# A change to a kernel

A Trainium2 kernel in raw Bass. Each change is traced through the code before it is run; then its result is given, and at the end why.

## The inputs

The reference program's inputs, by name, type and shape:

~~~text
L0_attn_hidden_states: float32 [4, 512, 512]
L0_attn_in_proj_w: float32 [2368, 512]
L0_attn_conv_w: float32 [1280, 1, 4]
L0_attn_conv_b: float32 [1280]
L0_attn_dt_bias: float32 [64]
L0_attn_A_log: float32 [64]
L0_attn_D: float32 [64]
L0_attn_norm_w: float32 [1024]
L0_attn_out_proj_w: float32 [512, 1024]
L0_ffn_SU_ug: float32 [512]
L0_ffn_SU_dp: float32 [2048]
L0_ffn_Wscale_ug: float32 [4096]
L0_ffn_Wscale_dp: float32 [512]
L0_ffn_W_up: float32 [2048, 512]
L0_ffn_W_gate: float32 [2048, 512]
L0_ffn_W_down: float32 [512, 2048]
~~~

## The kernel

This version passes the check below. Parts that the changes do not touch are left out, as marked.

~~~python
from contextlib import ExitStack
import math
import numpy as np
import concourse.bass as bass
from concourse import mybir
F32 = mybir.dt.float32
F32R = mybir.dt.float32r
ALU = mybir.AluOpType
ACT = mybir.ActivationFunctionType
P = 128
BATCH, SEQ, HID = 4, 512, 512
TOK = BATCH * SEQ
NT = TOK // P
KH = HID // P
FF = 2048
CH = 256
NC = FF // CH
FB = FF // P
G = TOK // 512
TPG = 512 // P
INTER, STATE, HEADS, HDIM = 1024, 128, 64, 16
NB = INTER // P
HPB = P // HDIM
NIN = 2 * NB + 3
BI_B, BI_C, BI_DT = 2 * NB, 2 * NB + 1, 2 * NB + 2
NCK = SEQ // P
EPS = 1e-5
C_H, C_I4, C_I2, C_END = 0, P, P + 4 * P, P + 4 * P + HEADS
_c = np.cumsum([0, KH, FB, 1, 1, NB, 40, 10, NB, HID]).tolist()
P_SUG, P_SUD, P_ALOG, P_DTB, P_D, P_CW, P_CB, P_NW, P_WDP, P_END = _c
PASSES = ((0, 0), (0, 1), (1, 0))
def wait(eng, sem, value):
    if isinstance(value, int) and value <= 0:
        return
    eng.wait_ge(sem, value)
def run(steps):
    for _ in steps:
        pass
class Chain:
    def __init__(self, eng, sem, base=0):
        self.eng, self.sem, self.n, self.base = eng, sem, 0, base
    def done(self, ins):
        self.n += 1
        ins.then_inc(self.sem, 1)
    def sync(self):
        wait(self.eng, self.sem, self.base + self.n)
    def step(self, ins):
        self.done(ins)
        self.sync()
def program(nc, x, wug, wsc, wdn, win, wout, cst, par, out):
    ug_s = nc.dram_tensor("ug_split", [NC, P, 2 * KH * 2 * CH], F32, kind="Internal").ap()
    dn_s = nc.dram_tensor("dn_split", [NC, P, 2 * 2 * HID], F32, kind="Internal").ap()
    in_s = nc.dram_tensor("in_split", [NIN + 1, P, 2 * HID], F32, kind="Internal").ap()
    out_s = nc.dram_tensor("out_split", [NB, P, 2 * HID], F32, kind="Internal").ap()
    with ExitStack() as ctx:
        res = ctx.enter_context(nc.sbuf_tensor("res", [P, NT, HID], F32))
        cs = ctx.enter_context(nc.sbuf_tensor("cs", [P, C_END], F32))
        pr = ctx.enter_context(nc.sbuf_tensor("pr", [P, P_END], F32))
        sug = ctx.enter_context(nc.sbuf_tensor("sug", [P, KH], F32))
        sud = ctx.enter_context(nc.sbuf_tensor("sud", [P, FB], F32))
        acol = ctx.enter_context(nc.sbuf_tensor("acol", [P, 1], F32))
        i2r = ctx.enter_context(nc.sbuf_tensor("i2r", [P, HEADS], F32R))
        ones = ctx.enter_context(nc.sbuf_tensor("ones", [P, P], F32))
        banks = [ctx.enter_context(nc.psum_tensor(f"bank{i}", [P, 512], F32)) for i in range(8)]
# ... lines 65 to 70 left out
def store(nc, s, out):
    with ExitStack() as ctx:
        s_out = ctx.enter_context(nc.semaphore("st_out"))
        block = ctx.enter_context(nc.Block())
        @block.sync
        def _(sp):
            sp.dma_start(out.rearrange("(t p) n -> p t n", p=P), s["res"][:]).then_inc(s_out, 16)
            sp.wait_ge(s_out, 16)
def prepare(nc, s, x, wug, wdn, win, wout, cst, par, ug_s, dn_s, in_s, out_s):
    res, cs, pr, banks = s["res"], s["cs"], s["pr"], s["banks"]
    with ExitStack() as ctx:
        def sb(name, shape, dt=F32):
            return ctx.enter_context(nc.sbuf_tensor(name, shape, dt))
        def sem(name):
            return ctx.enter_context(nc.semaphore(name))
# ... lines 86 to 95 left out
        s_st = [sem("p_st0"), sem("p_st1")]
        s_c, s_bf, s_dm, s_dsc, s_dhi, s_dlo = (sem(f"p_{n}") for n in ("c", "bf", "dm", "dsc", "dhi", "dlo"))
        s_ex, s_chi, s_clo = sem("p_ex"), sem("p_chi"), sem("p_clo")
        H = cs[:, C_H:C_H + P]
        NP = 7
        STAGES = FB.bit_length() - 1
        QD = FB // 4
        block = ctx.enter_context(nc.Block())
        def stored(eng, piece):
            wait(eng, s_st[piece % 2], 16 * (piece // 2 + 1) if piece >= 0 else 0)
        def ext(i):
            return (win if i < 5 else wout), (in_s if i < 5 else out_s), (i if i < 5 else i - 5)
        def put_ext(sp, i):
            piece = NC + i
            _, dst, at = ext(i)
            sp.dma_start(dst[4 * at:4 * at + 4].rearrange("b p (h n) -> p h b n", h=2),
                         wo[:, piece % 2].bitcast(F32)).then_inc(s_st[piece % 2], 16)
        def down_stored(eng, q):
            piece = NC + NP + q
            par_ = piece % 2
            before = (piece - 2) // 2 + 1 if q < 2 else (NC + NP + 1 - par_) // 2 + 2 * (q // 2)
            wait(eng, s_st[par_], 16 * before)
        @block.sync
        def _(sp):
# ... lines 120 to 130 left out
            for i in range(NP):
# ... lines 132 to 138 left out
                if i < 2:
                    wait(sp, s_lo, KH * (NC - 1 + i))
                    sp.dma_start(ug_s[NC - 2 + i], wo[:, piece % 2].rearrange("p h k n -> p (h k n)").bitcast(F32)).then_inc(s_st[piece % 2], 16)
                else:
                    put_ext(sp, i - 2)
# ... lines 144 to 146 left out
            for q in range(QD):
                piece = NC + NP + q
                wait(sp, s_dlo, 4 * (q + 1))
                for h in range(2):
                    dst = dn_s[2 * q + h].rearrange("p (l j n) -> p l j n", l=2, j=2)
                    sp.dma_start(dst, wo[:, piece % 2, :, 2 * h:2 * h + 2, :].bitcast(F32)).then_inc(s_st[piece % 2], 16)
            sp.wait_ge(s_x, 16)
            total0 = 16 * (8 + 2 * 2)
            total1 = 16 * (7 + 2 * 2)
            sp.wait_ge(s_st[0], total0)
            sp.wait_ge(s_st[1], total1)
        @block.gpsimd
        def _(pool):
            for c in range(NC):
                wait(pool, s_raw[c % 2], 16 * (c // 2 + 1))
                wait(pool, s_t2, 2 * (c - 1))
                for n, op in enumerate((ALU.add, ALU.subtract)):
                    pool.tensor_tensor(t1[:, c % 2, n::2, :], raw[:, c % 2, 0::2, :], raw[:, c % 2, 1::2, :], op).then_inc(s_t1, 1)
        @block.tensor
        def _(pe):
            pe.wait_ge(s_par, 32)
            for c in range(NC):
                pe.wait_ge(s_t2, 2 * (c + 1))
                for k in range(KH):
                    wait(pe, s_lo, KH * (c - 2) + k + 1)
                    pe.matmul(banks[4 * (c % 2) + k][:], H, t2[:, c % 2, k, :], start=True, stop=True).then_inc(s_mm, 1)
            src = da if STAGES % 2 == 0 else db
            pe.wait_ge(s_bf, 2 * STAGES)
            for j in range(FB):
                if j < 8:
                    pe.wait_ge(s_lo, KH * (NC - 2) + j + 1)
                else:
                    pe.wait_ge(s_dsc, j - 7)
                pe.matmul(banks[j % 8][:], H, src[:, j, :], start=True, stop=True).then_inc(s_dm, 1)
        @block.scalar
        def _(act):
# ... lines 183 to 199 left out
            for j in range(FB):
# ... lines 201 to 203 left out
                act.wait_ge(s_dsc, j + 1)
                act.copy(wo[:, (NC + NP + q) % 2, 0, j % 4, :], sc[:, j % 2, :]).then_inc(s_dhi, 1)
        @block.vector
        def _(dve):
            dve.memset(s["ones"][:], 1.0).then_inc(s_c, 1)
            dve.wait_ge(s_par, 32)
            dve.tensor_scalar(s["sug"][:], pr[:, P_SUG:P_SUG + KH], 1.0 / math.sqrt(HID), None, ALU.mult).then_inc(s_c, 1)
            dve.tensor_scalar(s["sud"][:], pr[:, P_SUD:P_SUD + FB], 0.5 / math.sqrt(FF), None, ALU.mult).then_inc(s_c, 1)
            dve.tensor_copy(s["i2r"][:], cs[:, C_I2:C_I2 + HEADS]).then_inc(s_c, 1)
            dve.wait_ge(s_ex, 1)
            dve.tensor_scalar(s["acol"][:], s["acol"][:], -1.0, None, ALU.mult).then_inc(s_c, 1)
            dve.wait_ge(s_c, 5)
            def butterfly(st):
                a, b = (da, db) if st % 2 == 0 else (db, da)
                w = 1 << st
                src = a[:].rearrange("p (u t w) n -> p u t (w n)", t=2, w=w)
                dst = b[:].rearrange("p (u t w) n -> p u t (w n)", t=2, w=w)
                wait(dve, s_bf, 2 * st)
                for t, op in enumerate((ALU.add, ALU.subtract)):
                    dve.tensor_tensor(dst[:, :, t, :], src[:, :, 0, :], src[:, :, 1, :], op).then_inc(s_bf, 1)
# ... lines 224 to 257 left out
def rsqrt(eng, ch, y, v, t, scale=1.0):
    I32 = mybir.dt.int32
    ch.step(eng.tensor_scalar(v, v, scale, EPS, ALU.mult, ALU.add))
    ch.step(eng.tensor_scalar(y.bitcast(I32), v.bitcast(I32), 1, None, ALU.arith_shift_right))
    ch.done(eng.tensor_scalar(v, v, -0.5, None, ALU.mult))
    ch.sync()
    ch.step(eng.tensor_scalar(y.bitcast(I32), y.bitcast(I32), -1.0, float(0x5F3759DF), ALU.mult, ALU.add))
    for _ in range(4):
        ch.step(eng.tensor_tensor(t, y, y, ALU.mult))
        ch.step(eng.tensor_tensor(t, t, v, ALU.mult))
        ch.step(eng.scalar_tensor_tensor(y, t, 1.5, y, ALU.add, ALU.mult))
# ... lines 269 to 285 left out
def ffn(nc, s, tag, ug_s, dn_s, wsc):
    res, cs, banks = s["res"], s["cs"], s["banks"]
    with ExitStack() as ctx:
        def sb(name, shape, dt=F32):
            return ctx.enter_context(nc.sbuf_tensor(f"f{tag}_{name}", shape, dt))
        def sem(name):
            return ctx.enter_context(nc.semaphore(f"f{tag}_{name}"))
# ... lines 293 to 305 left out
        U, D, T = banks[0:4], banks[4:6], banks[6:8]
        block = ctx.enter_context(nc.Block())
        @block.sync
        def _(sp):
            def load(c, p):
                wait(sp, s_d, 16 * (c - 1))
                wait(sp, s_wu[p], 0 if isinstance(c, int) else 32)
                for dst, src, landed in ((wu[p][:].rearrange("p h k n -> p (h k n)").bitcast(F32), ug_s, s_wu),
                                         (sc[p][:], wsc, s_wu),
                                         (wd[p][:].rearrange("p h k n -> p (h k n)").bitcast(F32), dn_s, s_wd)):
                    sp.dma_start(dst, src[bass.ds(c, 1)].rearrange("c p n -> (c p) n")).then_inc(landed[p], 16)
# ... lines 317 to 322 left out
        def _(pe):
            def turn(g):
                for i in range(TPG):
                    t = TPG * g + i
                    pe.wait_ge(s_xn, t + 1)
                    wait(pe, s_xlo, t - 1)
                    for k in range(KH):
                        ins = pe.transpose(T[i % 2][:, k * P:(k + 1) * P], xn[:, i, k * P:(k + 1) * P], cs[:, C_I4:C_I4 + P])
                    ins.then_inc(s_tr, 1)
            def up(n, c2, m):
# ... lines 333 to 337 left out
                for j in range(4):
                    wait(pe, s_sil if j < 2 else s_h, 2 * n - 1 + j % 2)
                    for k in range(KH):
                        for a, b in PASSES:
# ... lines 342 to 344 left out
            def down(n, c2, m):
                g, p = m % 4, m // 4
                if g == 0:
                    pe.wait_ge(s_wd[p], 16 * c2 + 16)
                pe.wait_ge(s_lo, 2 * n + 2)
                for t in range(TPG):
                    wait(pe, s_acc, 4 * n + t - 1)
                    for j in range(2):
                        for a, b in PASSES:
                            ins = pe.matmul(D[t % 2][:], hb[:, m % 2, a, j, t * P:(t + 1) * P], wd[p][:, b, j, :],
                                            start=(j == 0 and (a, b) == PASSES[0]), stop=(j == 1 and (a, b) == PASSES[-1]))
                    ins.then_inc(s_d, 1)
            def body(c2):
                first = isinstance(c2, int)
                for m in range(8):
                    n = 8 * c2 + m
                    up(n, c2, m)
                    if first and m < 3:
                        turn(m + 1)
                    if m:
                        down(n - 1, c2, m - 1)
                    elif not first:
                        down(n - 1, c2 - 1, 7)
# ... lines 368 to 373 left out
        def _(act):
            def turn(g):
                for i in range(TPG):
                    t = TPG * g + i
                    act.wait_ge(s_tr, t + 1)
                    act.copy(xT[:, 0, :, t * P:(t + 1) * P], T[i % 2][:].rearrange("p (k n) -> p k n", k=KH)).then_inc(s_xhi, 1)
            def body(c2):
                first = isinstance(c2, int)
                for m in range(8):
                    n, p = 8 * c2 + m, m // 4
                    if m % 4 == 0:
                        act.wait_ge(s_wu[p], 32 * c2 + 32)
                    for j in range(2):
                        act.wait_ge(s_u, 4 * n + j + 1)
                        wait(act, s_h, 2 * n - 1 + j)
                        act.activation(sil[:, j, :], U[j][:], ACT.Silu, scale=sc[p][:, j:j + 1]).then_inc(s_sil, 1)
                    for j in range(2):
                        act.wait_ge(s_h, 2 * n + j + 1)
                        wait(act, s_d, 4 * n - 4)
                        act.copy(hb[:, m % 2, 0, j, :], hf[:, j, :]).then_inc(s_hi, 1)
                    if first and m < 3:
                        turn(m + 1)
# ... lines 396 to 402 left out
            def rows(g):
                def free(i):
                    wait(dve, s_tr, TPG * (g - 1) + i + 1)
                    return s_xn
                wait(dve, s_xn, TPG * g)
                run(normalize(dve, st, mv, xn, [res[:, TPG * g + i, :] for i in range(TPG)], own, free))
            def turn(g):
                for i in range(TPG):
                    t = TPG * g + i
                    dve.wait_ge(s_xhi, t + 1)
                    at = slice(t * P, (t + 1) * P)
                    dve.tensor_tensor(xT[:, 1, :, at], T[i % 2][:].rearrange("p (k n) -> p k n", k=KH),
                                      xT[:, 0, :, at].bitcast(F32), ALU.subtract).then_inc(s_xlo, 1)
            def add(n, m):
                for t in range(TPG):
                    dve.wait_ge(s_d, 4 * n + t + 1)
                    r = res[:, TPG * (m % 4) + t, :]
                    dve.tensor_tensor(r, D[t % 2][:], r, ALU.add).then_inc(s_acc, 1)
            def body(c2):
                first = isinstance(c2, int)
                for m in range(8):
                    n, p = 8 * c2 + m, m // 4
                    if first and m < 3:
                        rows(m + 1)
                    if m % 4 == 0:
                        dve.wait_ge(s_wu[p], 32 * c2 + 32)
                    for j in range(2):
                        dve.wait_ge(s_sil, 2 * n + j + 1)
                        dve.wait_ge(s_u, 4 * n + j + 3)
                        wait(dve, s_hi, 2 * n - 1 + j)
                        wait(dve, s_lo, 2 * n - 1 + j)
                        dve.scalar_tensor_tensor(hf[:, j, :], U[2 + j][:], sc[p][:, 2 + j:3 + j], sil[:, j, :],
                                                 ALU.mult, ALU.mult).then_inc(s_h, 1)
                    for j in range(2):
                        dve.wait_ge(s_hi, 2 * n + j + 1)
                        dve.tensor_tensor(hb[:, m % 2, 1, j, :], hf[:, j, :], hb[:, m % 2, 0, j, :].bitcast(F32),
                                          ALU.subtract).then_inc(s_lo, 1)
                    if first and m < 3:
                        turn(m + 1)
                    if not (first and m == 0):
                        add(n - 1, (m - 1) % 8)
# ... lines 444 to 448 left out
            add(4 * NC - 1, 7)
def mixer(nc, s, in_s, out_s):
    res, cs, pr, banks, i2r, ones = s["res"], s["cs"], s["pr"], s["banks"], s["i2r"], s["ones"]
    RING = 4
    LCONV = 2 + NB
    POOL_M = {0: (2, 3), 1: (2, 3)}
    FIRST = 5
    USES = ([("in", 0, n) for n in range(FIRST, NIN)] + [("in", 1, n) for n in range(FIRST)]
            + [("out", 0, b) for b in range(NB)])
    LEAD = [u for u in USES if u[1]]
    LAST = [u for u in USES if not u[1]]
    with ExitStack() as ctx:
        def sb(name, shape, dt=F32):
            return ctx.enter_context(nc.sbuf_tensor(f"m_{name}", shape, dt))
        def sem(name):
            return ctx.enter_context(nc.semaphore(f"ms_{name}"))
# ... lines 465 to 470 left out
        Bf, Cf = sb("Bf", [P, SEQ]), sb("Cf", [P, SEQ])
# ... lines 472 to 476 left out
        GT = sb("GT", [P, SEQ])
# ... lines 478 to 480 left out
        L = sb("L", [P, 2, 4, SEQ])
# ... lines 482 to 485 left out
        sq, ss = sb("sq", [P, SEQ]), sb("ss", [P, SEQ])
        rr = sb("rr", [P, 3 * TPG])
# ... lines 488 to 490 left out
         s_xd, s_mv, s_mp, s_Y, s_S, s_st, s_O, s_E, s_ex, s_y, s_z, s_yf, s_ss, s_yh, s_yl, s_V, s_v,
         s_op, s_fin, s_own, s_po, s_z0) = (sem(n) for n in (
             "xn tr xhi xlo in os pev raw cv xcv zs u e ln a ah eh nu dw dt as ec es dg G B D gt bt dd X xp A sc "
             "xd mv mp Y S st O E ex y z yf ss yh yl V v op fin own po z0").split())
        s_w = [sem(f"w{i}") for i in range(RING)]
        PB, A, Y, X, S, O = banks[0:2], banks[2:4], banks[4], banks[5], banks[6], banks[7]
        OUT = [PB[0], PB[1], S, O]
        I = cs[:, C_I4:C_I4 + P]
        order = [BI_DT, BI_B, BI_C] + [i for b in range(NB) for i in (NB + b, b)]
        def ck(c):
            return slice(c * P, (c + 1) * P)
        def slot(use):
            return USES.index(use) % RING
        def loaded(q, use, uses):
            count = lambda some: sum(slot(u) == slot(use) for u in some)
            return 16 * (count(LEAD) + count(USES) * q + count(uses[:uses.index(use)]) + 1)
        def used(q, use):
            what, on, n = use
            if what == "in":
                return s_in, NIN * (q + on) + n + 1
            if n < NB - 1:
                return s_os, (NB - 1) * q + n + 1
            return s_op, TPG * (q + 1)
        block = ctx.enter_context(nc.Block())
        def over_sequences(eng, ahead, body):
            ahead(0)
            body(0, USES)
            with eng.Fori(1, BATCH - 1) as q:
                body(q, USES)
            body(BATCH - 1, LAST)
        @block.sync
        def _(sp):
            def load(use):
                what, _, n = use
                src = in_s[order[n]] if what == "in" else out_s[n]
                sp.dma_start(ring[slot(use)][:].rearrange("p h n -> p (h n)").bitcast(F32), src).then_inc(s_w[slot(use)], 16)
            def ahead(q):
                for i, use in enumerate(LEAD):
                    if i >= RING:
                        wait(sp, *used(-1, LEAD[i - RING]))
                    load(use)
            def body(q, uses):
                first = isinstance(q, int) and q == 0
                for use in uses:
                    before = [(q, u) for u in uses[:uses.index(use)] if slot(u) == slot(use)]
                    before = before or [(q - 1, u) for u in USES if slot(u) == slot(use) and (u in LEAD or not first)]
                    if before:
                        wait(sp, *used(*before[-1]))
                    load(use)
            over_sequences(sp, ahead, body)
        @block.tensor
        def _(pe):
            def in_proj(q, n, value):
                at = slot(("in", int(n < FIRST), n))
                w = ring[at][:].rearrange("p h (k m) -> p h k m", k=KH)
                for k in range(KH):
                    for i, (a, b) in enumerate(PASSES):
                        if k == 0 and i == 0:
                            pe.wait_ge(s_w[at], value)
                            pe.wait_ge(s_xlo, TPG * (q + 1))
                            wait(pe, s_pev, NIN * q + n - 1 if n >= 2 else NIN * q)
                        ins = pe.matmul(PB[n % 2][:], w[:, a, k, :], xT[:, b, k, :],
                                        start=(k == 0 and i == 0), stop=(k == KH - 1 and i == 2))
                        if k == KH - 1 and i == 2:
                            ins.then_inc(s_in, 1)
                        yield
            def turn(q):
                for i in range(TPG):
                    pe.wait_ge(s_xn, TPG * q + i + 1)
                    wait(pe, s_xlo, TPG * q + i - 1)
                    wait(pe, s_pev, NIN * q)
                    for k in range(KH):
                        ins = pe.transpose(PB[i % 2][:, ck(k)], xn[:, i, ck(k)], I)
                    ins.then_inc(s_tr, 1)
            def prepare_heads(q):
                pe.wait_ge(s_xcv, LCONV * q + 2)
                wait(pe, s_st, NB * q)
                wait(pe, s_z, NB * q)
                for c in range(NCK):
                    ins = pe.matmul(S[:, ck(c)], Bf[:, ck(c)], Cf[:, ck(c)], start=True, stop=True)
                ins.then_inc(s_G, 1)
                for c in range(3):
                    ins = pe.transpose(O[:, ck(c)], Bf[:, ck(c)], I)
                ins.then_inc(s_B, 1)
                pe.wait_ge(s_dt, q + 1)
                wait(pe, s_ex, NB * q)
                pe.wait_ge(s_dg, q + 1)
                for i in range(2):
                    pe.matmul(X[:, HEADS * (4 + i):HEADS * (5 + i)], ones[0:HEADS, :], dg[:, i, :], start=True, stop=True)
                for c in range(NCK):
                    ins = pe.transpose(X[:, HEADS * c:HEADS * (c + 1)], dtf[0:HEADS, ck(c)], cs[0:HEADS, C_I4:C_I4 + HEADS])
                ins.then_inc(s_D, 1)
            def decays(q, n):
                if n == 0:
                    pe.wait_ge(s_as, q + 1)
                wait(pe, s_sc, 64 * q + n - 1)
                h = n // 8 * HPB + 2 * (n % 4) + n // 4 % 2
                pe.matmul(A[n % 2][:], i2r[:, h:h + 1].to_broadcast([P, P]), aS[:], start=True, stop=True).then_inc(s_A, 1)
            def x_rows(q, b):
                pe.wait_ge(s_xcv, LCONV * q + 2 + b + 1)
                if b == 0:
                    pe.wait_ge(s_dd, q + 1)
                elif b == 1:
                    pe.wait_ge(s_xp, NB * q + 1)
                else:
                    pe.wait_ge(s_ex, NB * q + b - 1)
                for c in range(NCK):
                    ins = pe.transpose(X[:, ck(c)], xc[:, b % 2, ck(c)], I)
                ins.then_inc(s_X, 1)
            def head(q):
                x_rows(q, 0)
                for n in range(6):
                    decays(q, n)
                    yield
            def ahead(q):
                turn(q)
                for use in LEAD:
                    run(in_proj(q, use[2], loaded(q - 1, use, USES) if not isinstance(q, int) or q else
                                16 * (sum(slot(u) == slot(use) for u in LEAD[:LEAD.index(use)]) + 1)))
                prepare_heads(q)
                run(head(q))
            def body(q, uses):
                def ydiag(qd):
                    b, e = qd // 2, qd % 2
                    if e == 0:
                        wait(pe, s_y, NB * q + b)
                        if b == 0:
                            wait(pe, s_v, q)
                    pe.wait_ge(s_xp, NB * q + b + 1)
                    pe.wait_ge(s_mv, 2 * NB * q + qd + 1)
                    pe.wait_ge(s_mp, 2 * NB * q + qd + 1)
                    for c in range(NCK):
                        for j in range(4):
                            ins = pe.matmul(Y[32 * j:32 * j + 32, ck(c)], xp[:, b % 2, c, 2 * j + e, :], L[:, e, j, ck(c)],
                                            start=(e == 0 and c == 0), stop=(e == 1), skip_group_check=True)
                    ins.then_inc(s_Y, 1)
                def new_states(b):
                    pe.wait_ge(s_xd, 2 * (NB * q + b + 1))
                    if b:
                        pe.wait_ge(s_st, NB * q + b)
                    else:
                        pe.wait_ge(s_gt, q + 1)
                        pe.wait_ge(s_bt, q + 1)
                    for c in range(3):
                        ins = pe.matmul(S[:, ck(c)], Bt[:, c, :], xd[:, b % 2, c, :], start=True, stop=True)
                    ins.then_inc(s_S, 1)
                def tail(b):
                    ydiag(2 * b + 1)
                    if b < NB - 1:
                        pe.wait_ge(s_xp, NB * q + b + 2)
                    else:
                        pe.wait_ge(s_ex, NB * q + b)
                    if b == 0:
                        pe.wait_ge(s_es, q + 1)
                    pe.matmul(X[:], i2x[:, ck(b)], eS[:], start=True, stop=True).then_inc(s_E, 1)
                    pe.wait_ge(s_st, NB * q + b + 1)
                    wait(pe, s_z, NB * q + b)
                    for c in range(1, NCK):
                        ins = pe.matmul(O[:, ck(c)], sta[:, b % 2, c - 1, :], Cf[:, ck(c)], start=True, stop=True)
                    ins.then_inc(s_O, 1)
                def fills(i):
                    ins = [u for u in uses if u[0] == "in"]
                    if i >= len(ins):
                        return iter(())
                    return in_proj(q + ins[i][1], ins[i][2], loaded(q, ins[i], uses))
                more = uses is USES
                for b in range(NB):
# ... lines 658 to 663 left out
                    for e in range(2):
                        fill = fills(2 * b + e)
                        n = 8 * b + 4 * e
                        if e == 0 and b:
                            new_states(b - 1)
                        for j in range(2, 6):
                            if 0 < n and n + j < 8 * NB:
                                decays(q, n + j)
                            for _ in range(2):
                                next(fill, None)
                        run(fill)
                        if e == 1:
                            ydiag(2 * b)
                        elif b:
                            tail(b - 1)
                run(fills(2 * NB))
                new_states(NB - 1)
                tail(NB - 1)
                run(fills(2 * NB + 1))
                run(fills(2 * NB + 2))
                if more:
                    prepare_heads(q + 1)
                    pe.wait_ge(s_pev, NIN * (q + 1) + FIRST)
                    pe.wait_ge(s_gt, q + 2)
                    pe.wait_ge(s_bt, q + 2)
                else:
                    pe.wait_ge(s_pev, NIN * (q + 1))
                    pe.wait_ge(s_st, NB * (q + 1))
                    pe.wait_ge(s_z, NB * (q + 1))
                following = head(q + 1) if more else iter(())
                for b in range(NB):
                    at = slot(("out", 0, b))
                    pe.wait_ge(s_w[at], loaded(q, ("out", 0, b), uses))
                    pe.wait_ge(s_yl, NB * q + b + 1)
                    if b == NB - 1:
                        pe.wait_ge(s_ss, NB * (q + 1))
                        pe.wait_ge(s_y, NB * (q + 1))
                        for t in range(TPG):
                            ins = pe.matmul(Y[:, t:t + 1], ss[:, ck(t)], ones[:, 0:1], start=True, stop=True)
                        ins.then_inc(s_V, 1)
                    for t in range(TPG):
                        for i, (m, n) in enumerate(PASSES):
                            ins = pe.matmul(OUT[t][:], yh[:, b, m, ck(t)], ring[at][:, n, :],
                                            start=(b == 0 and i == 0), stop=(b == NB - 1 and i == 2))
                        if b == NB - 1:
                            ins.then_inc(s_op, 1)
                    if b < NB - 1:
                        ins.then_inc(s_os, 1)
                        next(following, None)
                run(following)
            over_sequences(pe, ahead, body)
        @block.scalar
        def _(act):
            def raw(q, n, col):
                at = (1, 2)[n] if n < 2 else 3 + 2 * (n - 2)
                act.wait_ge(s_in, NIN * q + at + 1)
                wait(act, s_cv, LCONV * q + n - 1)
                wait(act, s_xcv, LCONV * q + n - 1)
                act.copy(xr[:, n % 2, 3:3 + SEQ], PB[at % 2][:])
                w = P_CW + 4 * col
                act.activation(cv[:, n % 2, :], PB[at % 2][:], ACT.Identity, scale=pr[:, w + 3:w + 4],
                               bias=pr[:, P_CB + col:P_CB + col + 1]).then_inc(s_pev, 1)
            def conv_silu(q, n, dst):
                act.wait_ge(s_cv, LCONV * q + n + 1)
                act.activation(dst, cv[:, n % 2, :], ACT.Silu).then_inc(s_xcv, 1)
            def x_silu(q, b):
                wait(act, s_X, NB * q + b - 1)
                wait(act, s_y, NB * q + b - 1)
                conv_silu(q, 2 + b, xc[:, b % 2, :])
            def gate(q, b):
                act.wait_ge(s_in, NIN * q + 5 + 2 * b)
                wait(act, s_yf, NB * q + b - 1)
                act.activation(zs[:, b % 2, :], PB[(4 + 2 * b) % 2][:], ACT.Silu).then_inc(s_pev, 1)
            def turn(q):
                for i in range(TPG):
                    act.wait_ge(s_tr, TPG * q + i + 1)
                    wait(act, s_in, NIN * q)
                    act.copy(xT[:, 0, :, ck(i)], PB[i % 2][:].rearrange("p (k n) -> p k n", k=KH)).then_inc(s_xhi, 1)
            def times(q, b):
                act.wait_ge(s_E, NB * q + b + 1)
                wait(act, s_z, NB * q + b - 1)
                act.copy(ex[:, b % 2, :], X[:]).then_inc(s_ex, 1)
            def high(q, b):
                act.wait_ge(s_yf, NB * q + b + 1)
                wait(act, s_op, TPG * q)
                act.copy(yh[:, b, 0, :], y[:, b % 2, :]).then_inc(s_yh, 1)
            def first(q, between):
                act.wait_ge(s_in, NIN * q + 1)
                wait(act, s_dt, q)
                act.activation(du[:], PB[0][:], ACT.Identity, bias=pr[:, P_DTB:P_DTB + 1]).then_inc(s_pev, 1)
                raw(q, 0, NB)
                act.wait_ge(s_nu, q + 1)
# ... lines 756 to 764 left out
                wait(act, s_A, 64 * q)
                act.copy(aS[:], da[:]).then_inc(s_ah, 1)
                wait(act, s_O, NB * q)
                conv_silu(q, 0, Bf[:])
                raw(q, 2, 0)
                conv_silu(q, 1, Cf[:])
                next(between, None)
                x_silu(q, 0)
                gate(q, 0)
                act.wait_ge(s_ec, q + 1)
                wait(act, s_E, NB * q)
                act.copy(eS[:], ec[:]).then_inc(s_eh, 1)
                act.wait_ge(s_B, q + 1)
                act.copy(Bt[:].rearrange("p c n -> p (c n)"), O[:, 0:3 * P]).then_inc(s_bt, 1)
            def ahead(q):
                turn(q)
                first(q, iter(()))
            def body(q, uses):
                more = uses is USES
                def ending():
                    times(q, NB - 1)
                    yield
                    high(q, NB - 1)
                    yield
                for b in range(NB):
                    if b < NB - 1:
                        raw(q, 3 + b, b + 1)
                    elif more:
                        turn(q + 1)
                    if b:
                        times(q, b - 1)
                    if b < NB - 1:
                        x_silu(q, b + 1)
                        gate(q, b + 1)
                    if b:
                        high(q, b - 1)
                end = ending()
                if more:
                    first(q + 1, end)
                run(end)
            over_sequences(act, ahead, body)
        @block.vector
        def _(dve):
# ... lines 808 to 813 left out
            def tiles(q):
                return [res[:, bass.ds(TPG * q + i, 1), :].rearrange("p o n -> p (o n)") for i in range(TPG)]
            def rows(q, own):
                def free(i):
                    wait(dve, s_tr, TPG * (q - 1) + i + 1)
                    return s_xn
                return normalize(dve, st, mv, xn, tiles(q), own, free)
            def turn(q):
                for i in range(TPG):
                    dve.wait_ge(s_xhi, TPG * q + i + 1)
                    dve.tensor_tensor(xT[:, 1, :, ck(i)], PB[i % 2][:].rearrange("p (k n) -> p k n", k=KH),
                                      xT[:, 0, :, ck(i)].bitcast(F32), ALU.subtract).then_inc(s_xlo, 1)
            def conv(q, n, col, own):
                dve.wait_ge(s_pev, NIN * q + ((1, 2)[n] if n < 2 else 3 + 2 * (n - 2)) + 1)
                w = P_CW + 4 * col
                for k in range(3):
                    ins = dve.scalar_tensor_tensor(cv[:, n % 2, :], xr[:, n % 2, k:k + SEQ], pr[:, w + k:w + k + 1],
                                                   cv[:, n % 2, :], ALU.mult, ALU.add)
                    if k < 2:
                        own.step(ins)
                ins.then_inc(s_cv, 1)
            def quad_scans(q, qd):
                for j in range(4):
                    n = 4 * qd + j
                    dve.wait_ge(s_A, 64 * q + n + 1)
                    wait(dve, s_Y, 2 * NB * q + qd - 1)
                    dve.tensor_tensor_scan(L[:, qd % 2, j, :], A[n % 2][:], cs[:, C_I4:C_I4 + SEQ], 0.0,
                                           ALU.mult, ALU.add).then_inc(s_sc, 1)
            def padded(q, b):
                dve.wait_ge(s_X, NB * q + b + 1)
                wait(dve, s_Y, 2 * (NB * q + b - 1))
                xv = X[:].rearrange("p (c j e d) -> p c j e d", c=NCK, j=4, e=2)
                dv = dd[:, 0:NCK * HEADS].rearrange("p (c h) -> p c h", c=NCK)
                pv = xp[:, b % 2].rearrange("p c (j e) m -> p c j e m", e=2)
                for e in range(2):
                    dt = dv[:, :, HPB * b + e:HPB * (b + 1):2].unsqueeze(3).to_broadcast([P, NCK, 4, HDIM])
                    ins = dve.tensor_tensor(pv[:, :, :, e, HDIM * e:HDIM * (e + 1)], xv[:, :, :, e, :], dt, ALU.mult)
                ins.then_inc(s_xp, 1)
            def decayed(q, qd):
                b, e = qd // 2, qd % 2
                dve.wait_ge(s_sc, 64 * q + 4 * qd + 4)
                dve.wait_ge(s_xp, NB * q + b + 1)
                wait(dve, s_S, NB * q + b - 1)
                pv = xp[:, b % 2].rearrange("p c (j e) m -> p c j e m", e=2)[:, 0:3, :, e, HDIM * e:HDIM * (e + 1)]
                last = L[:, e].rearrange("p j (c l) -> p c j l", c=NCK)[:, 0:3, :, P - 1:P].to_broadcast([P, 3, 4, HDIM])
                out = xd[:, b % 2].rearrange("p c (j e d) -> p c j e d", j=4, e=2)[:, :, :, e, :]
                dve.tensor_tensor(out, pv, last, ALU.mult).then_inc(s_xd, 1)
            def times_g(q, qd):
                e = qd % 2
                dve.wait_ge(s_xd, 2 * NB * q + qd + 1)
                for j in range(4):
                    if j not in POOL_M[e]:
                        ins = dve.tensor_tensor(L[:, e, j, :], L[:, e, j, :], GT[:], ALU.mult)
                ins.then_inc(s_mv, 1)
            def even_heads(q, b):
                quad_scans(q, 2 * b)
                padded(q, b)
                decayed(q, 2 * b)
                times_g(q, 2 * b)
            def first(q, own, between):
                dve.wait_ge(s_pev, NIN * q + 1)
                wait(dve, s_es, q)
                dve.scalar_tensor_tensor(de[:], du[:], -1.0, du[:], ALU.mult, ALU.min).then_inc(s_nu, 1)
                conv(q, 0, NB, own)
                next(between, None)
                dve.wait_ge(s_e, q + 1)
                dve.tensor_scalar(dw[:], de[:], 1.0, None, ALU.add).then_inc(s_dw, 1)
                conv(q, 1, NB + 1, own)
                dve.wait_ge(s_dw, q + 1)
# ... lines 883 to 902 left out
                    ins = dve.tensor_scalar(dg[:, i, :], cs[0:HEADS, C_I2:C_I2 + HEADS], ec[0:HEADS, at:at + 1], None, ALU.mult)
                ins.then_inc(s_dg, 1)
                conv(q, 2, 0, own)
                next(between, None)
                dve.wait_ge(s_eh, q + 1)
                dve.tensor_tensor(eS[HEADS:P, :], ec[HEADS:P, :], eS[HEADS:P, :].bitcast(F32), ALU.subtract).then_inc(s_es, 1)
                dve.wait_ge(s_G, q + 1)
                wait(dve, s_mp, 2 * NB * q)
                wait(dve, s_mv, 2 * NB * q)
                dve.tensor_copy(GT[:], S[:]).then_inc(s_gt, 1)
                dve.wait_ge(s_D, q + 1)
                wait(dve, s_st, NB * q)
                dve.tensor_copy(dd[:], X[:, 0:6 * HEADS]).then_inc(s_dd, 1)
                dve.wait_ge(s_gt, q + 1)
                dve.wait_ge(s_dd, q + 1)
                even_heads(q, 0)
                run(between)
            def ahead(q):
                own = Chain(dve, s_own)
                run(rows(q, own))
                turn(q)
                first(q, own, iter(()))
                counts["ahead"] = own.n
            def body(q, uses):
                more = uses is USES
                own = Chain(dve, s_own, counts["ahead"] + counts.get("turn", 0) * q)
                def states(b):
                    dve.wait_ge(s_S, NB * q + b + 1)
                    wait(dve, s_O, NB * q + b - 1)
                    own.step(dve.tensor_copy(sta[:, b % 2, 0, :], S[:, ck(0)]))
                    for i in range(2):
                        at = HEADS * (4 + i) + HPB * b
                        decay = dd[:, at:at + HPB].unsqueeze(2).to_broadcast([P, HPB, HDIM])
                        own.step(dve.tensor_tensor(sta[:, b % 2, i + 1, :].rearrange("p (h d) -> p h d", h=HPB),
                                                   sta[:, b % 2, i, :].rearrange("p (h d) -> p h d", h=HPB), decay, ALU.mult))
                        ins = dve.tensor_tensor(sta[:, b % 2, i + 1, :], S[:, ck(i + 1)], sta[:, b % 2, i + 1, :], ALU.add)
                        if i == 0:
                            own.step(ins)
                    ins.then_inc(s_st, 1)
                def within(b):
                    dve.wait_ge(s_Y, 2 * (NB * q + b + 1))
                    wait(dve, s_ss, NB * q + b - 1)
                    wait(dve, s_yh, NB * q + b - 1)
                    wait(dve, s_yl, NB * q + b - 1)
                    dve.scalar_tensor_tensor(y[:, b % 2, :], xc[:, b % 2, :], pr[:, P_D + b:P_D + b + 1], Y[:],
                                             ALU.mult, ALU.add).then_inc(s_y, 1)
                def carried(b):
                    wait(dve, s_yf, NB * q + b - 1)
                    dve.wait_ge(s_O, NB * q + b + 1)
                    dve.wait_ge(s_ex, NB * q + b + 1)
                    dve.tensor_tensor(z[:, b % 2, P:SEQ], O[:, P:SEQ], ex[:, b % 2, P:SEQ], ALU.mult).then_inc(s_z, 1)
                def ending():
                    states(NB - 1)
                    yield
                    within(NB - 1)
                    carried(NB - 1)
                    yield
                    yield
                    dve.wait_ge(s_V, q + 1)
                    dve.tensor_copy(rr[:, 0:TPG], Y[:, 0:TPG]).then_inc(s_v, 1)
                    dve.wait_ge(s_v, q + 1)
                    rsqrt(dve, own, rr[:, TPG:2 * TPG], rr[:, 0:TPG], rr[:, 2 * TPG:3 * TPG], 1.0 / INTER)
                    for t, tile in enumerate(tiles(q)):
                        dve.wait_ge(s_op, TPG * q + t + 1)
                        dve.scalar_tensor_tensor(tile, OUT[t][:], rr[:, TPG + t:TPG + t + 1], tile,
                                                 ALU.mult, ALU.add).then_inc(s_fin, 1)
                    yield
                following = rows(q + 1, own) if more else iter(())
                for b in range(NB):
                    if b == NB - 1 and more:
                        turn(q + 1)
                    if b:
                        even_heads(q, b)
                    if b:
                        states(b - 1)
                        within(b - 1)
                    quad_scans(q, 2 * b + 1)
                    decayed(q, 2 * b + 1)
                    times_g(q, 2 * b + 1)
                    if b < NB - 1:
                        conv(q, 3 + b, b + 1, own)
                    if b:
                        carried(b - 1)
# ... lines 986 to 994 left out
        def _(pool):
            def times_g(q, qd):
                e = qd % 2
                if qd == 0:
                    pool.wait_ge(s_gt, q + 1)
                pool.wait_ge(s_xd, 2 * NB * q + qd + 1)
                for j in POOL_M[e]:
                    ins = pool.tensor_tensor(L[:, e, j, :], L[:, e, j, :], GT[:], ALU.mult)
                ins.then_inc(s_mp, 1)
            def body(q, uses):
                own = Chain(pool, s_po, (2 * NB - 1) * q)
                def combine(b):
                    pool.wait_ge(s_z, NB * q + b + 1)
                    v = y[:, b % 2, :]
                    own.step(pool.tensor_tensor(y[:, b % 2, P:SEQ], y[:, b % 2, P:SEQ], z[:, b % 2, P:SEQ], ALU.add))
                    pool.wait_ge(s_pev, NIN * q + 5 + 2 * b)
                    pool.tensor_tensor(v, v, zs[:, b % 2, :], ALU.mult).then_inc(s_yf, 1)
                    pool.wait_ge(s_yf, NB * q + b + 1)
                    wait(pool, s_ss, NB * q + b)
                    if b == 0:
                        wait(pool, s_V, q)
                        pool.tensor_tensor(ss[:], v, v, ALU.mult).then_inc(s_ss, 1)
                    else:
                        own.step(pool.tensor_tensor(sq[:], v, v, ALU.mult))
                        pool.tensor_tensor(ss[:], ss[:], sq[:], ALU.add).then_inc(s_ss, 1)
                def low(b):
                    pool.wait_ge(s_yh, NB * q + b + 1)
                    pool.tensor_tensor(yh[:, b, 1, :], y[:, b % 2, :], yh[:, b, 0, :].bitcast(F32), ALU.subtract).then_inc(s_yl, 1)
                for b in range(NB):
                    if b:
                        times_g(q, 2 * b)
                    if b >= 2:
                        low(b - 2)
                    times_g(q, 2 * b + 1)
                    if b:
                        combine(b - 1)
                low(NB - 2)
                combine(NB - 1)
                low(NB - 1)
                if uses is USES:
                    times_g(q + 1, 0)
            over_sequences(pool, lambda q: times_g(q, 0), body)
def kernel(**inputs):
    import concourse.bacc as _bacc
    from concourse.bass_utils import run_bass_kernel_spmd as _run
    I = {k.split("_", 1)[1]: np.asarray(v) for k, v in inputs.items()}
    f = np.float32
    def cols(v):
        return np.ascontiguousarray(v.reshape(-1, P).T)
    def rows(wT):
        K, N = wT.shape
        return wT.reshape(K // P, P, N).transpose(1, 0, 2).reshape(P, -1)
# ... lines 1047 to 1059 left out
    cst = np.concatenate([had, np.tile(eye, (1, 4)), np.tile(np.eye(HEADS, dtype=f), (2, 1))], 1)
    par = np.concatenate([
        cols(I["ffn_SU_ug"]), cols(I["ffn_SU_dp"]),
        np.tile(I["attn_A_log"], 2)[:, None], np.tile(I["attn_dt_bias"], 2)[:, None],
# ... lines 1064 to 1069 left out
    args = [nc.dram_tensor(k, v.shape, F32, kind="ExternalInput").ap() for k, v in arrays.items()]
    args.append(nc.dram_tensor("out", (TOK, HID), F32, kind="ExternalOutput").ap())
# ... lines 1072 to 1075 left out
~~~

## The check

Each version is built for the chip and then run in the instruction-level simulator with its race detector on. The run must end, and the outputs must be finite and agree with the reference within bounds. A version can fail by a data race, a semaphore race, a deadlock, NaN or inf, wrong values, a read of memory that it has not written, or a refusal by the build. The simulator fills memory that was never written with NaN and refuses most reads of bytes that still belong to an earlier tile. The race detector takes semaphore waits and drains, with what follows from them, as order. Queue order serves between TensorE's matmuls and transposes, except in the row-tile case below; on another engine it does not order a compute instruction's write after an earlier compute instruction's read, whatever the distance. It also counts as data races, when nothing orders them, two engines on one PSUM bank and 32-partition quadrant, reads included; two matmuls from different row tiles of one tiling mode into one bank and quadrant; and two Pool instructions in which different Q7 cores both read or both write the same 16 partitions, the cores being counted from each operand's start partition. A wait on an engine's compute instruction covers its earlier compute instructions. Most reads of SBUF or PSUM bytes last written under another tensor's name are refused, padding included.

## Change 1, to the kernel above

~~~diff
--- before.py
+++ after.py
@@ -452,6 +452,7 @@
     RING = 4
     LCONV = 2 + NB
     POOL_M = {0: (2, 3), 1: (2, 3)}
+    MIX = (1, 0, 1, 1, 2, 2, 2)
     FIRST = 5
     USES = ([("in", 0, n) for n in range(FIRST, NIN)] + [("in", 1, n) for n in range(FIRST)]
             + [("out", 0, b) for b in range(NB)])
@@ -494,7 +495,7 @@
              "xd mv mp Y S st O E ex y z yf ss yh yl V v op fin own po z0").split())
         s_w = [sem(f"w{i}") for i in range(RING)]
         PB, A, Y, X, S, O = banks[0:2], banks[2:4], banks[4], banks[5], banks[6], banks[7]
-        OUT = [PB[0], PB[1], S, O]
+        OUT = [PB[0], PB[1], S, Y]
         I = cs[:, C_I4:C_I4 + P]
         order = [BI_DT, BI_B, BI_C] + [i for b in range(NB) for i in (NB + b, b)]
         def ck(c):
@@ -564,14 +565,16 @@
                     ins.then_inc(s_tr, 1)
             def prepare_heads(q):
                 pe.wait_ge(s_xcv, LCONV * q + 2)
-                wait(pe, s_st, NB * q)
                 wait(pe, s_z, NB * q)
                 for c in range(NCK):
-                    ins = pe.matmul(S[:, ck(c)], Bf[:, ck(c)], Cf[:, ck(c)], start=True, stop=True)
+                    ins = pe.matmul(O[:, ck(c)], Bf[:, ck(c)], Cf[:, ck(c)], start=True, stop=True)
                 ins.then_inc(s_G, 1)
+                yield
+                pe.wait_ge(s_gt, q + 1)
                 for c in range(3):
                     ins = pe.transpose(O[:, ck(c)], Bf[:, ck(c)], I)
                 ins.then_inc(s_B, 1)
+                yield
                 pe.wait_ge(s_dt, q + 1)
                 wait(pe, s_ex, NB * q)
                 pe.wait_ge(s_dg, q + 1)
@@ -598,8 +601,10 @@
                     ins = pe.transpose(X[:, ck(c)], xc[:, b % 2, ck(c)], I)
                 ins.then_inc(s_X, 1)
             def head(q):
+                yield from prepare_heads(q)
+                yield
                 x_rows(q, 0)
-                for n in range(6):
+                for n in range(8):
                     decays(q, n)
                     yield
             def ahead(q):
@@ -607,15 +612,12 @@
                 for use in LEAD:
                     run(in_proj(q, use[2], loaded(q - 1, use, USES) if not isinstance(q, int) or q else
                                 16 * (sum(slot(u) == slot(use) for u in LEAD[:LEAD.index(use)]) + 1)))
-                prepare_heads(q)
                 run(head(q))
             def body(q, uses):
                 def ydiag(qd):
                     b, e = qd // 2, qd % 2
                     if e == 0:
                         wait(pe, s_y, NB * q + b)
-                        if b == 0:
-                            wait(pe, s_v, q)
                     pe.wait_ge(s_xp, NB * q + b + 1)
                     pe.wait_ge(s_mv, 2 * NB * q + qd + 1)
                     pe.wait_ge(s_mp, 2 * NB * q + qd + 1)
@@ -629,7 +631,6 @@
                     if b:
                         pe.wait_ge(s_st, NB * q + b)
                     else:
-                        pe.wait_ge(s_gt, q + 1)
                         pe.wait_ge(s_bt, q + 1)
                     for c in range(3):
                         ins = pe.matmul(S[:, ck(c)], Bt[:, c, :], xd[:, b % 2, c, :], start=True, stop=True)
@@ -645,6 +646,8 @@
                     pe.matmul(X[:], i2x[:, ck(b)], eS[:], start=True, stop=True).then_inc(s_E, 1)
                     pe.wait_ge(s_st, NB * q + b + 1)
                     wait(pe, s_z, NB * q + b)
+                    if b == 0:
+                        wait(pe, s_v, q)
                     for c in range(1, NCK):
                         ins = pe.matmul(O[:, ck(c)], sta[:, b % 2, c - 1, :], Cf[:, ck(c)], start=True, stop=True)
                     ins.then_inc(s_O, 1)
@@ -667,7 +670,7 @@
                         if e == 0 and b:
                             new_states(b - 1)
                         for j in range(2, 6):
-                            if 0 < n and n + j < 8 * NB:
+                            if 8 <= n + j < 8 * NB:
                                 decays(q, n + j)
                             for _ in range(2):
                                 next(fill, None)
@@ -681,25 +684,22 @@
                 tail(NB - 1)
                 run(fills(2 * NB + 1))
                 run(fills(2 * NB + 2))
-                if more:
-                    prepare_heads(q + 1)
-                    pe.wait_ge(s_pev, NIN * (q + 1) + FIRST)
-                    pe.wait_ge(s_gt, q + 2)
-                    pe.wait_ge(s_bt, q + 2)
-                else:
-                    pe.wait_ge(s_pev, NIN * (q + 1))
-                    pe.wait_ge(s_st, NB * (q + 1))
-                    pe.wait_ge(s_z, NB * (q + 1))
+                pe.wait_ge(s_pev, NIN * q + NIN + (FIRST if more else 0))
+                pe.wait_ge(s_st, NB * (q + 1))
+                pe.wait_ge(s_y, NB * (q + 1))
                 following = head(q + 1) if more else iter(())
+                next(following, None)
                 for b in range(NB):
                     at = slot(("out", 0, b))
                     pe.wait_ge(s_w[at], loaded(q, ("out", 0, b), uses))
                     pe.wait_ge(s_yl, NB * q + b + 1)
                     if b == NB - 1:
                         pe.wait_ge(s_ss, NB * (q + 1))
-                        pe.wait_ge(s_y, NB * (q + 1))
+                        pe.wait_ge(s_z, NB * (q + 1))
+                        if more:
+                            pe.wait_ge(s_bt, q + 2)
                         for t in range(TPG):
-                            ins = pe.matmul(Y[:, t:t + 1], ss[:, ck(t)], ones[:, 0:1], start=True, stop=True)
+                            ins = pe.matmul(O[:, t:t + 1], ss[:, ck(t)], ones[:, 0:1], start=True, stop=True)
                         ins.then_inc(s_V, 1)
                     for t in range(TPG):
                         for i, (m, n) in enumerate(PASSES):
@@ -709,7 +709,8 @@
                             ins.then_inc(s_op, 1)
                     if b < NB - 1:
                         ins.then_inc(s_os, 1)
-                        next(following, None)
+                        for _ in range(MIX[b]):
+                            next(following, None)
                 run(following)
             over_sequences(pe, ahead, body)
         @block.scalar
@@ -771,6 +772,10 @@
                 next(between, None)
                 x_silu(q, 0)
                 gate(q, 0)
+                act.wait_ge(s_G, q + 1)
+                wait(act, s_mp, 2 * NB * q)
+                wait(act, s_mv, 2 * NB * q)
+                act.copy(GT[:], O[:]).then_inc(s_gt, 1)
                 act.wait_ge(s_ec, q + 1)
                 wait(act, s_E, NB * q)
                 act.copy(eS[:], ec[:]).then_inc(s_eh, 1)
@@ -906,16 +911,13 @@
                 next(between, None)
                 dve.wait_ge(s_eh, q + 1)
                 dve.tensor_tensor(eS[HEADS:P, :], ec[HEADS:P, :], eS[HEADS:P, :].bitcast(F32), ALU.subtract).then_inc(s_es, 1)
-                dve.wait_ge(s_G, q + 1)
-                wait(dve, s_mp, 2 * NB * q)
-                wait(dve, s_mv, 2 * NB * q)
-                dve.tensor_copy(GT[:], S[:]).then_inc(s_gt, 1)
                 dve.wait_ge(s_D, q + 1)
                 wait(dve, s_st, NB * q)
                 dve.tensor_copy(dd[:], X[:, 0:6 * HEADS]).then_inc(s_dd, 1)
                 dve.wait_ge(s_gt, q + 1)
                 dve.wait_ge(s_dd, q + 1)
                 even_heads(q, 0)
+                quad_scans(q, 1)
                 run(between)
             def ahead(q):
                 own = Chain(dve, s_own)
@@ -959,7 +961,7 @@
                     yield
                     yield
                     dve.wait_ge(s_V, q + 1)
-                    dve.tensor_copy(rr[:, 0:TPG], Y[:, 0:TPG]).then_inc(s_v, 1)
+                    dve.tensor_copy(rr[:, 0:TPG], O[:, 0:TPG]).then_inc(s_v, 1)
                     dve.wait_ge(s_v, q + 1)
                     rsqrt(dve, own, rr[:, TPG:2 * TPG], rr[:, 0:TPG], rr[:, 2 * TPG:3 * TPG], 1.0 / INTER)
                     for t, tile in enumerate(tiles(q)):
@@ -976,7 +978,8 @@
                     if b:
                         states(b - 1)
                         within(b - 1)
-                    quad_scans(q, 2 * b + 1)
+                    if b:
+                        quad_scans(q, 2 * b + 1)
                     decayed(q, 2 * b + 1)
                     times_g(q, 2 * b + 1)
                     if b < NB - 1:
~~~

### Trace

1. Hunks in order.
   - `MIX` is added: seven generator trip counts.
   - `OUT[3]` moves from bank O to Y.
   - `prepare_heads` becomes a generator. G moves from S to O, the `s_st` wait goes, and a `s_gt` wait comes before the Bf transposes.
   - `head` includes `prepare_heads` and makes 8 decays instead of 6.
   - `ahead` drops its own `prepare_heads` call.
   - `ydiag` loses the `s_v` wait, `new_states` loses `s_gt`, and `tail(0)` gains `s_v`.
   - The decay guard in `body` becomes `8 <= n + j`.
   - The output section gets new waits, and V moves from Y to O.
   - The `GT` copy moves from Vector (reading S) to Scalar (reading O).
   - `quad_scans(q, 1)` moves into Vector's `first`.
   - The `rr` read moves from Y to O.

2. Decay and scan numbering. `head` issues n=0..7. In `body`, n=0 gives n+j=2..5, all refused. n=4 gives 6..9, of which 8 and 9 pass. n=8 gives 10..13. The last, n=60, gives 62 and 63. The total is 64 with none repeated. Vector scans quads 0 and 1 in `first`, skips quad 1 at b=0 by `if b:`, then does 2, 3 and so on to 15. `decays(8)` waits `s_sc` 64q+7, so scan 6 has freed A[0]. The counts agree.

3. The early scan of quad 1 overwrites `L[:, 1]`. Its wait is `s_Y` 2*NB*q + 0, so the last odd `ydiag` of the previous sequence is complete. That `ydiag` had waited for `s_mv` and `s_mp`, and Vector's `times_g` had followed `decayed`, so those readers are covered too.

4. Bank O through one sequence boundary (sequence 0 to 1, NB=8).
   - The G stage waits `s_z` 8, so `carried(7)` has read O.
   - Scalar copies after `s_G` 2 and increments `s_gt` to 2.
   - The Bf transposes wait `s_gt` 2.
   - Scalar copies Bt after `s_B` 2 and increments `s_bt` to 2.
   - V waits `s_bt` q+2 = 2 and `s_z` 8, then writes O columns 0..3.
   - Vector reads them after `s_V` 1 and increments `s_v`.
   - `tail(0)` of sequence 1 waits `s_v` 1 before its O matmuls.
   In the last sequence no G or B stage follows, and `s_z` alone closes V. In the first, `new_states(0)` waits `s_bt` 1 before any tail. Every pair of engines on O is separated.

5. Does dropping `s_gt` from `new_states` expose S? S no longer carries G. Its other reader is the output addition from `OUT[2]`. In sequence 1, `new_states(0)` waits `s_xd` 2*(8+1)=18, whose last increment is `decayed(1, 1)`. Vector issues that in `body`, after the `run(between)` that reads OUT. The wait covers it. Writing OUT[2] waits `s_st` NB*(q+1), so `states(7)` is finished.

6. GT. Scalar writes it after `s_mp` and `s_mv` reach 2*NB*q, so both multipliers of the earlier sequence are done. Vector waits `s_gt` before `even_heads`; Pool waits it at qd 0. Scalar may read PSUM and write SBUF, and both operands are [P, 512] F32. GT is written under the same name before every read.

7. Can Scalar's new `s_G` wait close a cycle? PE reaches G after `s_pev` NIN*(q+1)+5, `s_st` 8(q+1), `s_y` 8(q+1) and `s_z` 8(q+1). The fifth `s_pev` is `gate`, issued before the GT copy. The other three come from `states(7)`, `within(7)` and `carried(7)`, the first two pieces of Vector's `ending`. The `next(between, None)` lines in `first` run them before `dve.wait_ge(s_eh, q + 1)`. So Vector does not need the later Scalar `eS` copy before supplying them. There is no cycle here.

8. PE interleave by `MIX`: G before the loop; B after b=0; nothing at b=1; D after b=2; `x_rows` and decay 0 after b=3; decays 1,2 after b=4; 3,4 after b=5; 5,6 after b=6; decay 7 in `run(following)`.
   - B needs `s_gt`, from Scalar after G.
   - D needs `s_dg`, which Vector issues before waiting `s_eh`, and `s_ex` 8(q+1) from `times(7)`.
   - `x_rows` needs `s_dd`, which follows D.
   - Vector may sit in scan 7 until decay 7, after b=7. That group needs `s_yl`, `s_ss`, `s_z` and `s_bt`.
   These come from Pool, Scalar and the earlier `carried(7)`, none behind scan 7. Vector's later `s_op` wait follows naturally. Pool's `times_g(q + 1, 0)` comes after `low(7)`. No deadlock is found.

9. Startup and the last trip. `ahead` runs the full generator: the G, B and D waits are satisfied by `first(0)` on Scalar and Vector, and 8 decays feed both scan quads. In the last body `following` is empty, so `next(..., None)` is harmless, and `s_pev` waits only NIN*q+NIN.

10. Bank Y as OUT[3]. The write waits `s_y` NB*(q+1), so `within(7)` has read Y. The reader is Vector's final `scalar_tensor_tensor`, incrementing `s_fin`. What holds the next `ydiag(0)` behind that read? Its printed waits are `s_y` NB*q, `s_xp`, `s_mv` and `s_mp`. The `s_mv` and `s_xp` producers are in `first`, before `run(between)`, so they do not cover it. `decays(8)` and `decays(9)` wait scans 6 and 7, also now before the read.

11. PB gives further evidence on that question. OUT[0] and OUT[1] are PB, and the next sequence's first fill writes PB[1] at b=0. Its printed waits (`s_w`, `s_xlo`, `s_pev`) do not cover Vector's `s_fin` read either. The working version therefore must hold PE on that read inside the omitted start of the `for b` loop, ahead of the fills. `s_fin` has no printed waiter. A wait for all four tiles would also close Y; one for the first two alone would not. The exact value is omitted (part of `body`), so Y rests on it.

12. Bank X: D waits `s_ex` 8(q+1), `dd` is copied after `s_D`, and `x_rows` waits `s_dd`. `eS` still waits `s_E`. For Bt, the transposes follow `new_states(7)` on PE, and the Bt copy waits `s_B`, so the old Bt reads are complete.

13. Weighing. The scan counts, bank O lifecycle, GT ownership and generator order all close, with no certain fault. The riskiest new access is `ydiag(0)` writing Y after the output addition read it; the wait on `s_fin` implied for PB by the working version is the line expected to close it. Should that wait count only two tiles, a PSUM race would follow. The forecast is a pass, with that residual risk.

Verdict before the run: it passes the check (chance of passing: 76 in 100).

### Result

The version passed the check.

## Why change 1 passed

A near version deadlocked:

~~~text
DeadlockException: Deadlock detected!
simulate(): machine quiescent with 22 timeline(s) still parked — deadlock:
  Core 0: ACT waits for PE, PE waits for DVE, DVE waits for ACT.
  The program has branches, so an instruction said to be still to come may never run.
  Core 0: ACT is stuck at I-7347 (EventSemaphore, just before kernel.py:779): ms_G (Sem161) is 1 and must be >= 2. PE I-4685 (Matmult, kernel.py:571) would add 1, but comes 3 instructions after I-4682, where PE is stuck; 1 more instruction would add to it.
[cut]
~~~

From that version to this one:

~~~diff
--- before.py
+++ after.py
@@ -567,5 +567,4 @@
                 pe.wait_ge(s_xcv, LCONV * q + 2)
                 wait(pe, s_z, NB * q)
-                wait(pe, s_v, q)
                 for c in range(NCK):
                     ins = pe.matmul(O[:, ck(c)], Bf[:, ck(c)], Cf[:, ck(c)], start=True, stop=True)
~~~

The change puts G, the Bf transposes and V of one boundary in the same bank O, so the place of the `s_v` wait is the easiest thing to get wrong. `prepare_heads(q + 1)` issues G before the output loop, and V of sequence q comes only at `b == NB - 1`, after `s_bt` q+2.

The near version had `wait(pe, s_v, q)` ahead of G. Called for sequence 1, it needs `s_v` 1, which Vector adds only after `s_V` 1, and PE issues that V after this G. PE therefore waits on its own later work.

The message fits: ACT is stuck with `ms_G` at 1, needing 2, at `act.wait_ge(s_G, q + 1)`, and PE is stuck at I-4682, 3 instructions before I-4685. The cut text does not name PE's wait; it is `s_v`, since that wait is the only line that differs and without it the run ends. Vector likely stands at `s_eh`, whose Scalar copy follows the `s_G` wait.

This version keeps only the wait in `tail(0)`, which the near version had too: `wait(pe, s_v, q)` before the O matmuls. There V(q-1) is already issued, and G(q+1) follows that tail on PE, so the `rr` read is still ordered before every later write of O. The deciding rule comes from the code: a wait must not precede, on its own queue, the instruction that leads to its increment.

On a chip. No chip run of this version is shown, and a pass in the simulator leaves that open.

The trace in hindsight. The forecast was right. Step 4 decided it, with V's `s_v` closed at `tail(0)`; step 7 found no cycle through Scalar's new `s_G` wait, and step 8 traced the interleave. The counts hold: 8 decays in `head`, the rest to 64; `s_xd` 18; the `MIX` trips ending with decay 7 in `run(following)`.

Steps 10 and 11 rested on left-out lines: no printed line waits on `s_fin`, and the guard for bank Y was inferred from the PB banks. The pass settles that doubt only for the simulated run; it does not show the unseen line. Step 4 stands on printed code; step 7 also takes it that Vector's `body` hands `ending()` to `first(q + 1, ...)`, a call in left-out lines.

To carry over. When two uses of a PSUM bank are moved so that one engine issues them in a new order, check each reuse wait for an increment that depends on an instruction later on that same queue, and find the later place where the wait still precedes the next conflicting write.
